# A change to a kernel

A Trainium2 kernel in raw Bass. Each change is traced through the code before it is run; then its result is given, and at the end why.

## The inputs

From the reference program:

~~~python
kernel_name = 'mk_vit_tower_d1_tok_img768_r4_baa32f'
~~~

The reference program's inputs, by name, type and shape:

~~~text
x: float32 [128, 3, 64, 64]
L0_tok_W: float32 [192, 768]
L0_tok_b: float32 [192]
L0_attn_W_attn: float32 [192, 576]
L0_attn_b_attn: float32 [576]
L0_attn_W_proj: float32 [192, 192]
L0_attn_b_proj: float32 [192]
L0_ffn_norm_scale: float32 [192]
L0_ffn_gate_w: float32 [16, 192]
L0_ffn_gate_b: float32 [16]
L0_ffn_mlp1_w: float32 [16, 768, 192]
L0_ffn_mlp1_b: float32 [16, 768]
L0_ffn_mlp2_w: float32 [16, 192, 384]
L0_ffn_mlp2_b: float32 [16, 192]
~~~

## The kernel

This version passes the check below. Parts that the changes do not touch are left out, as marked.

~~~python
import math
from contextlib import ExitStack
import numpy as np
import concourse.bass as bass
from concourse import mybir
ALU = mybir.AluOpType
ACT = mybir.ActivationFunctionType
AX_X = mybir.AxisListType.X
F32 = mybir.dt.float32
BF16 = mybir.dt.bfloat16
I32 = mybir.dt.int32
U32 = mybir.dt.uint32
P = 128
# ... lines 14 to 17 left out
DIM = 192
# ... lines 19 to 28 left out
LIMIT, ALPHA = 7.0, 1.702
# ... lines 30 to 52 left out
GLU_B, LIN_B = 3 * INNER, 3 * INNER + ICH
# ... lines 54 to 81 left out
    put("grow", REGION)
    put("tile", FINAL - 1 - p[:, None])
    put("next", FINAL - p[:, None])
    put("past", -P * (FINAL - 1 - p[:, None]))
    put("row", P - p[:, None])
    put("pad", TOKENS + p[:, None])
    put("before", p[:, None] < p[None, :])
    put("token", p[:, None] + P * np.arange(TILES)[None, :])
    put("tie", (EXPERTS - 1 - np.arange(EXPERTS)[None, :]) / EXPERTS)
    put("owed", ADDS_FROM + 16 * ((p[:, None] + EARLY) // ADDS))
    put("tile_e", EARLY - 1 - p[:, None])
    put("next_e", EARLY - p[:, None])
    put("spot_e", P * (EARLY - 1 - p[:, None]) + P)
    put("heads", p[:, None] + REGION * np.arange(ADDS)[None, :])
    put("owed_e", ADDS_FROM + 16 * (p[:, None] // ADDS))
    return c
def build(nc, x, consts, w_tok, b_tok, w_qkv, b_qkv, w_proj, nscale, w_gate, b_gate,
          w1, b1, w2, b2, out):
    routed = nc.dram_tensor("routed_rows", (SPARE + P, ROW), F32, kind="Internal").ap()
    with ExitStack() as ctx:
        def sb(name, shape, dt=F32):
            return ctx.enter_context(nc.sbuf_tensor(name, shape, dt))
        def bank(name):
            return ctx.enter_context(nc.psum_tensor(name, [P, 512], F32))
        def sem(name):
            return ctx.enter_context(nc.semaphore(name))
        banks = [bank(f"bank{i}") for i in range(8)]
        cst = sb("cst", [P, C_N])
        def const(name, rows=P):
            a, b = C_COLS[name]
            return cst[0:rows, a:b]
        ident = const("ident")
        w1_sb = sb("w1_sb", [P, EXPERTS, W1_N])
        w2_sb = sb("w2_sb", [P, EXPERTS, ICH, DIM])
        wtok_sb = sb("wtok_sb", [P, PCH, DIM])
        wqkv_all = sb("wqkv_sb", [P, 1160])
        wqkv_sb = wqkv_all[0:HALF + 1, 0:6 * DIM].rearrange("p (c f) -> p c f", c=2)
        wproj_sb = sb("wproj_sb", [P, YCH, DIM])
        wgate_sb = sb("wgate_sb", [HALF + 1, 2, EXPERTS])
        b2_sb = sb("b2_sb", [EXPERTS, DIM])
        b1_sb = sb("b1_sb", [2 * ICH * EXPERTS, P])
        btok_bc = sb("btok_bc", [P, DIM])
        nscale_bc, normed = sb("nscale_bc", [P, DIM]), sb("normed", [P, DIM])
        spare_w = sb("spare_w", [P, 1])
        ones_bf = sb("ones_bf", [P, P], BF16)
        before_bf = sb("before_bf", [P, P], BF16)
        token_i, head_i = sb("token_i", [P, TILES], I32), sb("head_i", [P, ADDS], I32)
        zero_row = sb("zero_row", [P, ROW])
        h0 = sb("h0", [P, TILES, DIM])
        base = h0
# ... lines 132 to 137 stand in the diff
        rope_c, rope_s = sb("rope_c", [P, 2 * DIM]), sb("rope_s", [P, 2 * DIM])
        qk = sb("qk", [P, 2 * DIM])
        qT = sb("qT", [HALF, 2, P])
        k_spread_all = sb("k_spread", [P, 2, IMGS, HH * SEQ])
        k_spread = k_spread_all[0:HALF].rearrange("p c i (h k) -> p c (i h k)", h=HH).rearrange(
            "p c (j h i k) -> p c j h i k", j=PAIRS, h=HH, i=2)
        half_s, sc1, sc2, prob = (sb(n, [P, HEADS, SEQ]) for n in ("half_s", "sc1", "sc2", "prob"))
        rmax, rsum, rinv = (sb(n, [P, HEADS]) for n in ("rmax", "rsum", "rinv"))
        rinv_own = sb("rinv_own", [P, 2, HEADS])
        p_pair = sb("p_pair", [P, HEADS, 2, SEQ])
        pT = sb("pT", [P, HEADS, GROUP])
        p_spread = sb("p_spread", [P, HEADS, P])
        yT = sb("yT", [P, YCH, P])
        h1 = sb("h1", [P, DIM])
        stats2, mv2 = sb("stats2", [P, 6]), sb("mv2", [P, 2])
        eps2, power2, ve2, roots = (sb(n, [P, 2]) for n in ("eps2", "power2", "ve2", "roots"))
        gain, shift = sb("gain", [P, 1]), sb("shift", [P, 2])
        packet = [sb(f"packet{i}", [P, ROW]) for i in range(PACKETS)]
        tT = sb("tT", [HALF + 1, 2, P])
        top_v, top_i = sb("top_v", [P, 8]), sb("top_i", [P, 8], U32)
        top_d, top_e, top_w = sb("top_d", [P, TOPK]), sb("top_e", [P, TOPK]), sb("top_w", [P, TOPK])
        esum, einv = sb("esum", [P, 1]), sb("einv", [P, 1])
        onehot = sb("onehot", [P, TOPK, EXPERTS])
        onehot_w = sb("onehot_w", [P, TOPK, EXPERTS])
        onehot_r = sb("onehot_r", [P, TOPK, EXPERTS])
        combT = sb("combT", [EXPERTS, P])
        chosen = sb("chosen", [P, EXPERTS], BF16)
        chosen_before = sb("chosen_before", [P, EXPERTS], BF16)
        place = sb("place", [P, EXPERTS])
        row_i = [sb(f"row_i{i}", [P, TOPK], I32) for i in range(PACKETS)]
        cnt = sb("cnt", [P, EXPERTS])
        cnt_i, cnt_i2 = sb("cnt_i", [P, EXPERTS], I32), sb("cnt_i2", [P, EXPERTS], I32)
        ntile, tend = sb("ntile", [P, EXPERTS]), sb("tend", [P, EXPERTS])
        passed = sb("passed", [P, EXPERTS])
        of_tile = sb("of_tile", [P, 11])
        ends_at = sb("ends_at", [P, EXPERTS])
        key, first, begun, mine = (sb(n, [P, EXPERTS]) for n in ("key", "first", "begun", "mine"))
        inside, at_row, at_mine = (sb(n, [P, EXPERTS]) for n in ("inside", "at_row", "at_mine"))
        left, lefts, numbers = (sb(n, [P, EXPERTS]) for n in ("left", "lefts", "numbers"))
        above, above_n = (a[:, 0:EXPERTS * EXPERTS].rearrange("p (e f) -> p e f", e=EXPERTS) for a in (rope_c, rope_s))
        pad_to = sb("pad_to", [P, SLOTS], I32)
        table_i = sb("table_i", [1, 4, SLOTS], I32)
        ones_f = sb("ones_f", [P, EXPERTS])
        full_i, full_i2 = sb("full_i", [P, EXPERTS], I32), sb("full_i2", [P, EXPERTS], I32)
        full, fend, fjump = sb("full", [P, EXPERTS]), sb("fend", [P, EXPERTS]), sb("fjump", [P, EXPERTS])
        fpassed, fends_at, fjumped = (sb(n, [P, EXPERTS]) for n in ("fpassed", "fends_at", "fjumped"))
        of_early = sb("of_early", [P, 8])
        capped, taken = sb("capped", [P, EXPERTS + 1]), sb("taken", [P, EXPERTS + 1])
        NX = 16
        NY = 8
        rows = [wtok_sb[:].rearrange("p c d -> p (c d)")[:, ROW * i:ROW * (i + 1)] for i in range(5)]
        rows += [x_sb[i][:, 4:6, :].rearrange("p c t -> p (c t)")[:, 0:ROW] for i in range(2)]
        rows += [wproj_sb[:].rearrange("p c d -> p (c d)")[:, ROW * i:ROW * (i + 1)] for i in range(2)]
        rows += [pT[:].rearrange("p h q -> p (h q)")[:, 0:ROW], p_pair[:].rearrange("p h i k -> p (h i k)")[:, 0:ROW]]
        rows += [a[:, 0:ROW] for a in (rope_c, rope_s, qk)]
        rows += [k_spread_all[:, i].rearrange("p i a -> p (i a)")[:, INNER:INNER + ROW] for i in range(2)]
        rT = [sb(f"rT{i}", [P, 2, P]) for i in range(2)]
        w1_now = [sb(f"w1_now{i}", [P, W1_N]) for i in range(2)] + [wqkv_all[:, 0:W1_N]]
        row_w = sb("row_w", [P, NX])
        row_to = sb("row_to", [P, NY], I32)
        gate_act = [k_spread_all[:, b].rearrange("p i a -> p (i a)")[:, 0:INNER] for b in range(2)]
        lin = [v_sb[:, b, 0:INNER] for b in range(2)]
        act_sb = [p_spread[:, ICH * b:ICH * (b + 1), :] for b in range(4)]
        y_out = [x_sb[b // 2][:, 2 * (b % 2):2 * (b % 2) + 2, :].rearrange("p c t -> p (c t)")[:, 0:DIM]
                 for b in range(4)]
        y_out += [a[:].rearrange("p h k -> p (h k)") for a in (half_s, sc1, sc2, prob)]
        ps_e, ps_b = banks[0][:, 0:DIM], banks[0][:, 256:256 + DIM]
        ps_qk = banks[1][:, 0:2 * DIM]
        def turned(b, a, rows=HALF):
            return banks[b][0:rows, a:a + 2 * P].rearrange("p (c t) -> p c t", c=2)
        ps_yT = banks[2][:, 0:YCH * P].rearrange("p (c t) -> p c t", c=YCH)
        ps_r, ps_cnt = banks[2][:, 384:384 + EXPERTS], banks[2][:, 416:416 + EXPERTS]
        ps_qT, ps_g = turned(3, 0), banks[3][:, 256:256 + EXPERTS]
        ps_kT = turned(4, 0)
        ps_v, ps_p = banks[5][:, 0:DIM], banks[5][:, 256:256 + DIM]
        ps_xT, ps_tT = turned(6, 0), turned(6, 256)
        ps_s, ps_cT = banks[7][:, 0:HEADS * GROUP], banks[7][0:EXPERTS, 384:384 + P]
        ps_b_late, ps_r_late, ps_cnt_late = banks[6][:, 0:DIM], banks[5][:, 0:EXPERTS], banks[5][:, 32:32 + EXPERTS]
        ps_full, ps_etab = banks[2][:, 432:432 + EXPERTS], banks[4][0:1, 256:256 + 4 * EARLY]
        ps_r_drain, ps_cT_drain = banks[1][:, 0:EXPERTS], banks[6][0:EXPERTS, 0:P]
        ps_tab, ps_valid = banks[7][0:1, 0:4 * FINAL], banks[7][:, 384:384 + FINAL]
        ps_b1 = banks[4][:, 0:2 * ICH * EXPERTS]
        ps_glu, ps_lin = [banks[0], banks[1]], [banks[2], banks[3]]
        ps_rT, ps_rT_early = [turned(4, 0, P), turned(5, 0, P)], [turned(b, a, P) for b in (4, 2) for a in (0, 256)]
        ps_yo = [banks[6][:, 0:DIM], banks[7][:, 0:DIM]]
        consts_in, wtok_in, wqkv_in, wsmall_in = sem("consts_in"), sem("wtok_in"), sem("wqkv_in"), sem("wsmall_in")
        btok_in = sem("btok_in")
        x_in = [sem("x_in0"), sem("x_in1")]
# ... lines 226 to 232 stand in the diff
                 "ve2_ready roots_ready base_ready gain_ready shift_ready normed_ready t_row_ready t_turned "
                 "tT_ready gated top_v_ready top_i_ready top_d_ready top_e_ready einv_ready top_w_ready "
                 "onehot_ready onehot_w_ready comb_ready token_ready chosen_ready ranked comb_turned "
                 "combT_ready b2_done base_full place_ready onehot_r_ready row_i_ready "
                 "chosen_before_ready").split()
        s = {n: sem(n) for n in names}
        scattered = [sem(f"scattered{i}") for i in range(PACKETS)]
        early_counted, early_step, early_turned, early_ready = (
            sem(n) for n in ("early_counted", "early_step", "early_turned", "early_ready"))
        counted, table_step, table_turned, pad_to_ready, table_ready, heads_out = (
            sem(n) for n in ("counted", "table_step", "table_turned", "pad_to_ready", "table_ready", "heads_out"))
        rows_in = [sem(f"rows_in{i}") for i in range(NX)]
        r_names = ("rows_turned rT_ready w1_ready noted first_done gate_ready lin_ready clip_ready act_ready "
                   "experts_done row_to_ready y_out_ready").split()
        r = {n: sem("r_" + n) for n in r_names}
        added = [sem(f"r_added{i}") for i in range(ADDS)]
        def wait(eng, semaphore, count):
            if not (isinstance(count, int) and count <= 0):
                eng.wait_ge(semaphore, count)
        def rows_out(t, buf):
            return (t - buf) * 16 * TOPK // PACKETS
        def alone(eng):
            eng.nop(nofuse=True)
        def unrolled(stages, tiles, step):
            for n in range(tiles + stages - 1):
                step(lambda k: n - k if 0 <= n - k < tiles else None,
                     lambda k, back=0: min(max(n - back - k + 1, 0), tiles), n)
        def bias_of(t):
            return ps_b_late if t >= TILES - 3 else ps_b
        def ranks_of(t):
            return ps_r_late if t >= TILES - 2 else ps_r_drain if t >= TILES - 5 else ps_r
        def turned_weights_of(t):
            return ps_cT_drain if TILES - 5 <= t < TILES - 3 else ps_cT
        def pipeline(eng, stages, tiles, step, unroll, looped=None, begin=0):
            first = -(-stages // unroll) * unroll
            last = first + ((looped or tiles) - first) // unroll * unroll
            def written_out(n):
                step(lambda k: n - k if 0 <= n - k < tiles else None,
                     lambda k, back=0: min(max(n - back - k + 1, 0), tiles), n)
            for n in range(begin, first):
                written_out(n)
            with eng.Fori(first, last - unroll + 1, unroll) as n0:
                for u in range(unroll):
                    step(lambda k: n0 + (u - k), lambda k, back=0: n0 + (u - k + 1 - back), u)
            for n in range(last, tiles + stages - 1):
                written_out(n)
        def owed_to(j, buf):
            if isinstance(j, int):
                return ADDS_FROM + 16 * (j // ADDS + 1) if j >= 0 else 0
            return (j - buf % ADDS) * (16 // ADDS) + (ADDS_FROM + 16)
# ... lines 283 to 288 left out
        def slots_of(pair, n):
            if pair is None:
# ... lines 291 to 295 left out
        def _(sp):
# ... lines 297 to 309 left out
            def load_x(t, buf):
                wait(sp, s["embedded"], t - 1)
# ... lines 312 to 349 left out
            sp.wait_ge(s["embedded"], TILES)
# ... lines 351 to 373 left out
        def _(pe):
# ... lines 375 to 378 left out
            def embed(t, buf, loads):
# ... lines 380 to 382 left out
                last.then_inc(s["embedded"], 1)
# ... lines 384 to 399 left out
            def qk_product(t):
                pe.wait_ge(s["xnT_ready"], t + 1)
# ... lines 402 to 507 left out
            def drain_turn(t):
                bank_free(("tT_ready", t), ("xnT_ready", TILES), ("combT_ready", min(t - 1, TILES - 3)))
# ... lines 510 to 513 left out
            def drain_bias(t):
                bank_free(("base_full", t), ("h0_ready", TILES))
# ... lines 516 to 564 left out
            def step(tile, seen, n):
# ... lines 566 to 568 left out
                if 1 < n < FILLING:
                    bank_free(("h0_ready", n))
                    embed(n, par, 16 * (n // 2 + 1))
                if tile(1) is not None:
                    bank_free(("xnT_ready", seen(1, 1)), ("tT_ready", seen(5, 1)))
                    turn_halves(tile(1), ps_xT, xn, "xn_ready", "xn_turned")
                if tile(2) is not None:
# ... lines 576 to 579 left out
                if tile(5) is not None:
                    bank_free(("tT_ready", seen(5, 1)), ("xnT_ready", seen(1)))
# ... lines 582 to 587 left out
                if tile(1) is not None:
                    bank_free(("rope_s_ready", seen(1, 1)))
                    qk_product(tile(1))
                if tile(6) is not None:
# ... lines 592 to 600 left out
                if tile(4) is not None:
                    bank_free(("h1_ready", seen(4, 1)), ("v_ready", seen(1, 1)))
                    project(tile(4))
                if tile(0) is not None and n >= FILLING:
                    t = tile(0)
                    bank_free(("h0_ready", seen(0, 1)), ("base_full", seen(6, 1)))
                    embed(t, par, 16 * (t // 2 + 1))
                if n == 0:
                    embed(0, 0, 16)
                    bank_free(("h0_ready", 1))
# ... lines 611 to 618 left out
                if tile(5) is not None:
                    bank_free(("top_i_ready", seen(5, 1)), ("qT_ready", seen(2)))
                    gate(tile(5))
                if tile(2) is not None:
                    bank_free(("sc1_ready", seen(2, 1)), ("combT_ready", seen(6)))
                    scores(tile(2))
                if tile(6) is not None:
                    bank_free(("base_full", seen(6, 1)), ("h0_ready", seen(0)))
# ... lines 627 to 633 left out
                if tile(1) is not None:
                    bank_free(("v_ready", seen(1, 1)), ("h1_ready", seen(4)))
                    v_product(tile(1))
                if tile(3) is not None:
# ... lines 638 to 679 left out
        def _(act):
# ... lines 681 to 689 left out
            def spread_keys(t):
                act.wait_ge(s["k_turned"], t + 1)
                wait(act, s["scores_done"], t)
                for h in range(HH):
                    last = nc.scalar.activation(
                        k_spread[:, :, :, h], ps_kT.rearrange("p c (j i k) -> p c j i k", j=PAIRS, i=2),
                        ACT.Copy, scale=const("head", HALF)[:, h:h + 1])
# ... lines 697 to 704 left out
            def gate(j, buf):
# ... lines 706 to 708 left out
                for c in range(ICH):
                    a = c * P
                    last = nc.scalar.activation(gate_act[b][:, a:a + P], ps_glu[b][:, a:a + P], ACT.Silu,
                                                bias=weights_of(j, buf)[:, GLU_B + c:GLU_B + c + 1], scale=ALPHA)
# ... lines 713 to 723 left out
            def note_weight(j, buf, expert):
                wait(act, r["y_out_ready"], j - NX + 1)
                nc.scalar.activation(row_w[:, buf:buf + 1], rows[buf][:, bass.ds(expert + W_AT, 1)], ACT.Copy,
                                     scale=1.0 / ALPHA).then_inc(r["noted"], 1)
# ... lines 728 to 734 left out
            def step(tile, seen, n):
                if tile(3) is not None:
# ... lines 737 to 741 left out
                if tile(1) is not None:
                    move(tile(1), xnT[0:HALF], ps_xT, "xn_turned", "v_done", "xnT_ready")
                if tile(2) is not None:
# ... lines 745 to 750 left out
                def turn_t():
                    if tile(5) is not None:
# ... lines 753 to 755 left out
                def turn_comb():
                    if tile(6) is not None:
                        move(tile(6), combT[:], turned_weights_of(tile(6)), "comb_turned", "b2_done", "combT_ready")
                if n <= TILES:
                    turn_t()
                    if tile(4) is not None:
                        turn_y(tile(4))
                    if tile(2) is not None:
                        spread_keys(tile(2))
                    turn_comb()
                    if tile(3) is not None:
                        spread_probs(tile(3))
                elif n == TILES + 1:
                    turn_y(last - 2)
                    turn_t()
                    spread_keys(last)
                    spread_probs(last - 1)
                    turn_comb()
                elif n == TILES + 2:
                    turn_y(last - 1)
                    turn_t()
                    spread_probs(last)
                    turn_y(last)
                    turn_comb()
                else:
                    turn_t()
                    turn_comb()
                    if n == TILES + 4:
                        act.wait_ge(s["proj_done"], TILES)
                        turned_early(1)
                        early[2] = expert_of(2)
                        copy_w1(2, 2, early[2])
                if tile(4) is not None:
                    t = tile(4)
                    act.wait_ge(s["shift_ready"], t + 1)
                    act.wait_ge(s["gain_ready"], t + 1)
                    wait(act, s["t_row_ready"], t)
                    nc.scalar.activation(normed[:], h1[:], ACT.Identity, bias=shift[:, 0:1], scale=roots[:, 0:1]
                                         ).then_inc(s["normed_ready"], 1)
                    nc.scalar.activation(h0[:, t, :], h1[:], ACT.Identity, bias=shift[:, 1:2], scale=gain[:]
                                         ).then_inc(s["base_ready"], 1)
                if n == TILES + 2:
                    act.wait_ge(early_ready, 1)
                    act.wait_ge(setup_dve, 5)
                    act.wait_ge(experts_in, 16 * LOADS_E * EXPERTS)
                    for j in range(2):
                        early[j] = expert_of(j)
                        copy_w1(j, j, early[j])
                if tile(5) is not None:
                    t = tile(5)
# ... lines 806 to 811 stand in the diff
                    nc.scalar.activation(spare_w[:], spare_w[:], ACT.Silu)
                    for j in range(3, EARLY):
                        early[j] = expert_of(j)
            unrolled(STAGES, TILES, step)
            gate(0, 0)
            copy_w1(3, 3, early[3])
            gate(1, 1)
            copy_w1(4, 4, early[4])
            gate(2, 2)
            copy_w1(5, 5, early[5])
            turned_early(2)
            gate(3, 3)
            for j in range(EARLY):
                note_weight(j, j, early[j])
            gate(4, 4)
            gate(5, 5)
            act.wait_ge(table_ready, 1)
            new = [(j, j) for j in (EARLY, EARLY + 1)]
            experts = [expert_of(j) for j, buf in new]
            for at, e in zip(new, experts):
                copy_w1(*at, e)
            for at in new:
                turned_rows(*at)
            for at, e in zip(new, experts):
                note_weight(*at, e)
            def r_step(pair, seen, n):
                new, old = slots_of(pair(0), n), slots_of(pair(1), n - 1)
                experts = [act.value_load(table_i[0:1, 0, bass.ds(j, 1)], min_val=0, max_val=EXPERTS - 1)
                           for j, buf in new]
                for at in old[0:1]:
                    gate(*at)
                for at, e in list(zip(new, experts))[0:1 if old else 2]:
                    copy_w1(*at, e)
                for at in new:
                    turned_rows(*at)
                for at in old[1:2]:
                    gate(*at)
                if old:
                    for at, e in list(zip(new, experts))[1:2]:
                        copy_w1(*at, e)
                for at, e in zip(new, experts):
                    note_weight(*at, e)
            pipeline(act, R_STAGES, R_PAIRS, r_step, NX // 2, SLOTS // 2, EARLY_PAIRS + 1)
        @block.vector
        def _(dve):
            V = nc.vector
            V.memset(chosen_before[:], 0.0).then_inc(s["chosen_before_ready"], 1)
            dve.wait_ge(setup_pool, 3)
            dve.wait_ge(consts_in, 16)
            V.tensor_copy(before_bf[:], const("before")).then_inc(setup_dve, 1)
            V.tensor_copy(head_i[:], const("heads"))
            V.tensor_copy(token_i[:], const("token")).then_inc(setup_dve, 1)
            pke = [P, TOPK, EXPERTS]
            phk = [P, HEADS, SEQ]
            def h0_of(t):
                return h0[:, bass.ds(t, 1), :].rearrange("p a d -> p (a d)")
            def scale_norm():
                dve.wait_ge(wsmall_in, 16 * 6)
                V.tensor_scalar(nscale_bc[:], nscale_bc[:], T_SCALE, None, ALU.mult).then_inc(setup_dve, 1)
                dve.wait_ge(setup_dve, 3)
            def embed_add(t):
                dve.wait_ge(s["embedded"], t + 1)
                if t == 0:
                    dve.wait_ge(btok_in, 16)
                V.tensor_tensor(h0_of(t), ps_e, btok_bc[:], ALU.add).then_inc(s["h0_ready"], 1)
            def embed_stats(t):
                dve.wait_ge(s["h0_ready"], t + 1)
                alone(dve)
                V.bn_stats(stats1[:], h0_of(t)).then_inc(s["stats1_ready"], 1)
            def embed_aggr(t):
# ... lines 882 to 892 stand in the diff
                cos = const("cos").unsqueeze(1).to_broadcast([P, 2 * HEADS, HD])
                sin = const("sin").rearrange("p (f u) -> p f u", u=2).unsqueeze(1).to_broadcast(
                    [P, 2 * HEADS, HD // 2, 2])
                V.tensor_tensor(rope_c[:].rearrange("p (h d) -> p h d", d=HD),
                                ps_qk.rearrange("p (h d) -> p h d", d=HD), cos, ALU.mult
                                ).then_inc(s["rope_c_ready"], 1)
                V.tensor_tensor(rope_s[:].rearrange("p (h f u) -> p h f u", h=2 * HEADS, u=2),
                                view[:, :, :, ::-1], sin, ALU.mult).then_inc(s["rope_s_ready"], 1)
            def rope_add(t):
                dve.wait_ge(s["rope_s_ready"], t + 1)
                wait(dve, s["k_turned"], t)
                V.tensor_tensor(qk[:], rope_c[:], rope_s[:], ALU.add).then_inc(s["qk_ready"], 1)
            def score_first(t):
                dve.wait_ge(s["scores_done"], t + 1)
                of_pair = ps_s.rearrange("p (h i k) -> p h i k", h=HEADS, i=2)
                V.scalar_tensor_tensor(half_s[:], of_pair[:, :, 0], const("own")[:, 0:1],
                                       const("causal").unsqueeze(1).to_broadcast(phk), ALU.mult, ALU.add
                                       ).then_inc(s["half_s_ready"], 1)
            def score_second(t):
                of_pair = ps_s.rearrange("p (h i k) -> p h i k", h=HEADS, i=2)
                dve.wait_ge(s["half_s_ready"], t + 1)
                V.scalar_tensor_tensor(sc1[:], of_pair[:, :, 1], const("own")[:, 1:2], half_s[:], ALU.mult, ALU.add
                                       ).then_inc(s["sc1_ready"], 1)
            def score_max(t):
                dve.wait_ge(s["sc1_ready"], t + 1)
                V.tensor_reduce(rmax[:], sc1[:], AX_X, ALU.max).then_inc(s["rmax_ready"], 1)
            def score_minus_max(t):
                dve.wait_ge(s["rmax_ready"], t + 1)
                wait(dve, s["prob_ready"], t)
                V.tensor_tensor(sc2[:], sc1[:], rmax[:].unsqueeze(2).to_broadcast(phk), ALU.subtract
                                ).then_inc(s["sc2_ready"], 1)
            def prob_sum(t):
                dve.wait_ge(s["prob_ready"], t + 1)
                V.tensor_reduce(rsum[:], prob[:], AX_X, ALU.add).then_inc(s["rsum_ready"], 1)
            def prob_inverse(t):
                dve.wait_ge(s["rsum_ready"], t + 1)
                V.reciprocal(rinv[:], rsum[:]).then_inc(s["rinv_done"], 1)
            def prob_inverse_own(t):
                dve.wait_ge(s["rinv_done"], t + 1)
                wait(dve, s["p_pair_ready"], 2 * t)
                V.tensor_tensor(rinv_own[:], rinv[:].unsqueeze(1).to_broadcast([P, 2, HEADS]),
                                const("odd").unsqueeze(2).to_broadcast([P, 2, HEADS]), ALU.mult
                                ).then_inc(s["rinv_ready"], 1)
            def normalise(t):
                dve.wait_ge(s["rinv_ready"], t + 1)
                for i in range(2):
                    V.tensor_tensor(p_pair[:, :, i], prob[:], rinv_own[:, i].unsqueeze(2).to_broadcast(phk), ALU.mult
                                    ).then_inc(s["p_pair_ready"], 1)
            def turn_probs(t):
                dve.wait_ge(s["p_pair_ready"], 2 * (t + 1))
# ... lines 943 to 945 left out
            def attn_add(t):
# ... lines 947 to 949 left out
                V.tensor_tensor(h1[:], ps_p, h0_of(t), ALU.add).then_inc(s["h1_ready"], 1)
# ... lines 951 to 958 left out
            def norm2(t):
                dve.wait_ge(s["normed_ready"], t + 1)
                wait(dve, scattered[t % PACKETS], rows_out(t, t % PACKETS))
                V.tensor_tensor(packet[t % PACKETS][:, 0:DIM], normed[:], nscale_bc[:], ALU.mult
# ... lines 963 to 967 left out
            def top_index(t):
# ... lines 969 to 972 left out
                V.tensor_scalar(top_d[:], top_v[:, 0:TOPK], top_v[:, 0:1], None, ALU.subtract
# ... lines 974 to 987 left out
            def top_weights(t):
                dve.wait_ge(s["einv_ready"], t + 1)
                V.tensor_scalar(top_w[:], top_e[:], einv[:], None, ALU.mult).then_inc(s["top_w_ready"], 1)
            def weigh_experts(t):
                dve.wait_ge(s["top_w_ready"], t + 1)
                V.tensor_tensor(onehot_w[:], onehot[:], top_w[:].unsqueeze(2).to_broadcast(pke), ALU.mult
# ... lines 994 to 1008 left out
            def place_chosen(t):
                dve.wait_ge(s["place_ready"], t + 1)
                V.tensor_tensor(onehot_r[:], onehot[:], place[:].unsqueeze(1).to_broadcast(pke), ALU.mult
# ... lines 1012 to 1034 left out
            def product(j, buf):
# ... lines 1036 to 1039 left out
                V.scalar_tensor_tensor(act_sb[buf % 4].rearrange("p c t -> p (c t)"), gate_act[b], SILU_LIMIT, lin[b],
                                       ALU.min, ALU.mult).then_inc(r["act_ready"], 1)
            def weigh(j, buf):
# ... lines 1043 to 1048 left out
                V.tensor_scalar(y_out[buf % NY], ps_yo[buf % 2], row_w[:, buf:buf + 1], None, ALU.mult
# ... lines 1050 to 1057 left out
            def early_counts():
# ... lines 1059 to 1064 left out
                etab(3, V.tensor_tensor_scan, fend[:], ones_f[:], full[:], 0.0, ALU.mult, ALU.add)
                etab(3, V.tensor_scalar, fjump[:], full[:], -float(P), float(REGION), ALU.mult, ALU.add)
                etab(4, V.tensor_scalar, fpassed[:], fend[:], const("tile_e"), None, ALU.is_le)
                etab(4, V.tensor_scalar, fends_at[:], fend[:], const("next_e"), None, ALU.is_equal)
                etab(4, V.tensor_scalar, capped[:, 1:EXPERTS + 1], fend[:], float(EARLY), float(P), ALU.min, ALU.mult)
                assert early_made[0] == EARLY_SOON
            def early_table():
                etab(6, V.tensor_tensor, fjumped[:], fpassed[:], fjump[:], ALU.mult)
                etab(6, V.tensor_reduce, e_column[4], fpassed[:], AX_X, ALU.add)
                etab(7, V.tensor_reduce, e_column[7], fends_at[:], AX_X, ALU.max)
                etab(8, V.tensor_tensor, taken[:, 0:EXPERTS], capped[:, 1:EXPERTS + 1], capped[:, 0:EXPERTS], ALU.subtract)
                etab(9, V.tensor_reduce, e_column[5], fjumped[:], AX_X, ALU.add)
                etab(10, V.tensor_scalar, e_column[0], e_column[4], float(EXPERTS - 1), None, ALU.min)
                etab(11, V.scalar_tensor_tensor, e_column[2], e_column[7], 16.0, const("owed_e"), ALU.mult, ALU.add)
# ... lines 1079 to 1085 left out
            def first_biases():
# ... lines 1087 to 1089 left out
                V.tensor_scalar(w1_sb[:, :, GLU_B:GLU_B + ICH], b1_now[:, :, 0], ALPHA, None, ALU.mult).then_inc(setup_dve, 1)
                V.tensor_scalar(w1_sb[:, :, LIN_B:LIN_B + ICH], b1_now[:, :, 1], 1.0, None, ALU.add).then_inc(setup_dve, 1)
            def step(tile, seen, n):
                def at(stage, work, *buf):
                    if tile(stage) is not None:
                        work(tile(stage), *buf)
                if n < FILLING:
                    at(0, embed_add)
                    at(0, embed_stats)
                    at(0, embed_aggr)
                at(6, mark_experts)
                at(6, choose_experts)
                at(3, prob_sum)
                at(6, top_weights)
                at(3, prob_inverse)
                at(3, prob_inverse_own)
                at(6, weigh_experts)
                if n >= TILES:
                    at(3, normalise)
                at(6, combine)
                at(6, note_token)
                at(1, rope_products)
                at(3, turn_probs)
                if n == TILES + 1:
                    early_counts()
                if n > TILES + 1:
                    at(6, place_all)
                    at(6, place_chosen)
                    at(6, place_sum)
                if n == TILES + 2:
                    early_table()
                if n < TILES + 3:
                    at(4, attn_add)
                    at(4, attn_stats)
                    if n < TILES + 2:
                        at(6, place_all)
                    at(4, attn_aggr)
                at(1, rope_add)
                if n < TILES + 2:
                    at(6, place_chosen)
                    at(6, place_sum)
                if n == TILES + 2:
                    early_done()
                    first_biases()
                    at(4, norm2)
                    attn_add(TILES - 1)
                    attn_stats(TILES - 1)
                    attn_aggr(TILES - 1)
                if n >= FILLING:
                    at(0, embed_add)
                    at(0, embed_stats)
                at(5, top_max)
                if n >= FILLING:
                    at(0, embed_aggr)
                at(5, top_index)
                at(2, score_first)
                at(2, score_second)
# ... lines 1147 to 1153 stand in the diff
                if n < TILES + STAGES - 2:
                    at(6, add_bias)
            unrolled(STAGES, TILES, step)
            made = [0]
            def tab(needs, op, *args):
                if needs:
                    dve.wait_ge(table_step, needs)
                op(*args).then_inc(table_step, 1)
                made[0] += 1
            column = [of_tile[:, i:i + 1] for i in range(11)]
            pee = [P, EXPERTS, EXPERTS]
            linear(0, 0)
            dve.wait_ge(counted, 1)
            tab(0, V.scalar_tensor_tensor, cnt_i[:], ps_cnt_late, float(P - 1), taken[:, 0:EXPERTS], ALU.add, ALU.subtract)
            tab(0, V.tensor_tensor, cnt[:, 0:EXPERTS], ps_cnt_late, taken[:, 0:EXPERTS], ALU.subtract)
            tab(1, V.tensor_scalar, cnt_i2[:], cnt_i[:], P.bit_length() - 1, None, ALU.logical_shift_right)
            tab(2, V.tensor_tensor, key[:], cnt[:, 0:EXPERTS], const("tie"), ALU.add)
            tab(3, V.tensor_copy, ntile[:], cnt_i2[:])
            tab(4, V.tensor_tensor, above, key[:].unsqueeze(1).to_broadcast(pee), key[:].unsqueeze(2).to_broadcast(pee), ALU.is_ge)
            tab(6, V.tensor_tensor, above_n, above, ntile[:].unsqueeze(1).to_broadcast(pee), ALU.mult)
            tab(7, V.tensor_reduce, tend[:], above_n, AX_X, ALU.add)
            tab(8, V.tensor_tensor, first[:], tend[:], ntile[:], ALU.subtract)
            tab(8, V.tensor_scalar, passed[:], tend[:], const("tile"), None, ALU.is_le)
            tab(8, V.tensor_scalar, ends_at[:], tend[:], const("next"), None, ALU.is_equal)
            tab(9, V.tensor_scalar, begun[:], first[:], const("tile"), None, ALU.is_le)
            tab(9, V.tensor_scalar, inside[:], first[:], -float(P), const("past"), ALU.mult, ALU.subtract)
            tab(12, V.tensor_tensor, mine[:], begun[:], passed[:], ALU.subtract)
            tab(13, V.scalar_tensor_tensor, at_row[:], inside[:], -float(P), const("region"), ALU.add, ALU.add)
            tab(13, V.tensor_tensor, left[:], cnt[:, 0:EXPERTS], inside[:], ALU.subtract)
            linear(1, 1)
            product(0, 0)
            tab(15, V.tensor_tensor, at_row[:], at_row[:], taken[:, 0:EXPERTS], ALU.add)
            tab(17, V.tensor_tensor, at_mine[:], at_row[:], mine[:], ALU.mult)
            tab(17, V.tensor_tensor, lefts[:], left[:], mine[:], ALU.mult)
            tab(17, V.tensor_tensor, numbers[:], const("expert"), mine[:], ALU.mult)
            tab(11, V.tensor_reduce, column[7], ends_at[:], AX_X, ALU.max)
            tab(14, V.tensor_reduce, column[5], mine[:], AX_X, ALU.add)
            tab(18, V.tensor_reduce, column[4], at_mine[:], AX_X, ALU.add)
            tab(19, V.tensor_reduce, column[3], lefts[:], AX_X, ALU.add)
            tab(20, V.tensor_reduce, column[0], numbers[:], AX_X, ALU.add)
            tab(22, V.scalar_tensor_tensor, column[9], column[5], 0.5, column[7], ALU.is_lt, ALU.max)
            tab(24, V.scalar_tensor_tensor, column[1], column[3], float(P), column[4], ALU.min, ALU.add)
            tab(26, V.scalar_tensor_tensor, column[2], column[9], 16.0, const("owed"), ALU.mult, ALU.add)
            tab(28, V.tensor_scalar, column[10], column[2], -16.0, None, ALU.add)
            assert made[0] == TABLE_STEPS
            add_bias(TILES - 1)
            product(1, 1)
            dve.wait_ge(table_turned, 1)
            V.tensor_copy(table_i[:, :, EARLY:SLOTS], ps_tab.rearrange("p (a j) -> p a j", a=4)).then_inc(table_ready, 1)
            V.tensor_scalar(pad_to[:, EARLY:SLOTS], ps_valid, const("row"), const("pad"), ALU.is_lt, ALU.mult
# ... lines 1204 to 1214 left out
            for j in range(2, EARLY):
                weigh(j, j)
            dve.wait_ge(table_ready, 1)
            dve.wait_ge(pad_to_ready, 1)
            def r_step(pair, seen, n):
                for at in slots_of(pair(1), n - 1):
                    linear(*at)
                    product(*at)
                for at in [] if isinstance(pair(2), int) and pair(2) < EARLY_PAIRS else slots_of(pair(2), n - 2):
                    weigh(*at)
            pipeline(dve, R_STAGES, R_PAIRS, r_step, NX // 2, SLOTS // 2, EARLY_PAIRS + 1)
        @block.gpsimd
        def _(pool):
            G = nc.gpsimd
            G.memset(ones_bf[:], 1.0).then_inc(setup_pool, 1)
            G.memset(zero_row[:], 0.0).then_inc(setup_pool, 1)
            G.memset(capped[:, 0:1], 0.0)
            G.memset(taken[:, EXPERTS:EXPERTS + 1], 0.0)
            for buf in packet:
                G.memset(buf[:], 0.0)
            G.memset(p_spread[:], 0.0)
            G.memset(v_sb[:, :, DIM + 1:V_N], 0.0)
            G.memset(v_sb[:, :, DIM:DIM + 1], 1.0)
            G.memset(spare_w[:], 0.0)
            G.memset(eps2[:, 0:1], T_EPS)
            G.memset(eps2[:, 1:2], EPS)
            G.memset(power2[:], -0.5)
            G.memset(ones_f[:], 1.0).then_inc(setup_pool, 1)
            pool.wait_ge(setup_pool, 3)
            def scatter(t, k0, k1):
                buf = t % PACKETS
                pool.wait_ge(s["row_i_ready"], t + 1)
                pool.wait_ge(s["comb_ready"], t + 1)
                pool.wait_ge(s["token_ready"], t + 1)
                alone(pool)
                for k in range(k0, k1):
                    G.indirect_dma_start(out=routed, out_offset=bass.IndirectOffsetOnAxis(
                        ap=row_i[t % PACKETS][:, k:k + 1].bitcast(U32), axis=0),
                        in_=packet[buf][:], in_offset=None).then_inc(scattered[buf], 16)
            def clear_head(i):
                pool.wait_ge(setup_dve, 3)
                alone(pool)
                G.indirect_dma_start(out=routed, out_offset=bass.IndirectOffsetOnAxis(
                    ap=head_i[:, i:i + 1].bitcast(U32), axis=0),
                    in_=zero_row[:], in_offset=None).then_inc(added[i], 16)
            def embed_root(t):
                pool.wait_ge(s["mv1_ready"], t + 1)
                alone(pool)
                G.tensor_scalar(ve1[:], mv1[:, 1:2], 1.0, EPS, ALU.mult, ALU.add).then_inc(s["ve1_ready"], 1)
# ... lines 1264 to 1269 stand in the diff
                G.tensor_tensor(ve2[:], mv2[:, 1:2].to_broadcast([P, 2]), eps2[:], ALU.add).then_inc(s["ve2_ready"], 1)
                pool.wait_ge(s["ve2_ready"], t + 1)
                wait(pool, s["normed_ready"], t)
                wait(pool, s["base_ready"], t)
                G.tensor_tensor(roots[:], ve2[:], power2[:], ALU.pow).then_inc(s["roots_ready"], 1)
                pool.wait_ge(s["roots_ready"], t + 1)
                G.tensor_scalar(gain[:], roots[:, 1:2], 1.0, None, ALU.add).then_inc(s["gain_ready"], 1)
                G.tensor_scalar(shift[:], roots[:], mv2[:, 0:1], -1.0, ALU.mult, ALU.mult).then_inc(s["shift_ready"], 1)
            def normalise(t):
                pool.wait_ge(s["rinv_ready"], t + 1)
                wait(pool, s["pT_ready"], t)
                for i in range(2):
                    G.tensor_tensor(p_pair[:, :, i], prob[:], rinv_own[:, i].unsqueeze(2).to_broadcast(
                        [P, HEADS, SEQ]), ALU.mult).then_inc(s["p_pair_ready"], 1)
            def step(tile, seen, n):
                late, now = n - STAGES, n - STAGES + 1
                drained = n > TILES + 2
                if tile(3) is not None and n < TILES:
                    normalise(tile(3))
                if 0 <= late and not drained:
                    scatter(late, 2, TOPK)
                if tile(4) is not None:
                    attn_roots(tile(4))
                if tile(0) is not None:
                    embed_root(tile(0))
                if 2 <= n < 2 + ADDS:
                    clear_head(n - 2)
                if 0 <= now and not drained:
                    pool.wait_ge(s["pv_done"], tile(3) + 1)
                    scatter(now, 0, 2)
                if n == TILES + 3:
                    scatter(late, 2, TOPK)
                if drained:
                    scatter(now, 0, TOPK)
            unrolled(STAGES, TILES, step)
            pool.wait_ge(base_out, 16 * TILES)
            pool.wait_ge(dump_out, 16)
            pool.wait_ge(table_ready, 1)
            def r_step(tile, seen, n):
                if tile(2) is not None:
                    j, b = tile(2), (n - 2) % NX
                    known = isinstance(j, int)
                    if not (known and j == EARLY):
                        if b % ADDS > 0:
                            owed = pool.value_load(table_i[0:1, 2, bass.ds(j, 1)], min_val=ADDS_FROM, max_val=16 * SLOTS)
                        if b % ADDS < ADDS - 1 and not (known and j < ADDS):
                            owed_wrap = pool.value_load(table_i[0:1, 3, bass.ds(j, 1)], min_val=ADDS_FROM, max_val=16 * SLOTS)
                        alone(pool)
                    pool.wait_ge(r["row_to_ready"], j + 1)
# ... lines 1319 to 1328 left out
                    G.indirect_dma_start(out=out, out_offset=bass.IndirectOffsetOnAxis(
# ... lines 1330 to 1375 left out
~~~

## The check

Each version is built for the chip and then run in the instruction-level simulator with its race detector on. The run must end, and the outputs must be finite and agree with the reference within bounds. A version can fail by a data race, a semaphore race, a deadlock, NaN or inf, wrong values, a read of memory that it has not written, or a refusal by the build. The simulator fills memory that was never written with NaN and refuses most reads of bytes that still belong to an earlier tile.

## Change 1, to the kernel above

~~~diff
--- before.py
+++ after.py
@@ -132,6 +132,7 @@
         v_sb = sb("v_sb", [P, 2, 2 * DIM])
         x_sb = [sb(f"x_sb{i}", [P, PCH, P]) for i in range(2)]
         stats1, mv1, ve1, rstd1 = sb("stats1", [P, 6]), sb("mv1", [P, 2]), sb("ve1", [P, 1]), sb("rstd1", [P, 1])
+        shift1 = sb("shift1", [P, 1])
         xn = sb("xn", [P, DIM])
         xnT_all = sb("xnT", [P, 2, P])
         xnT = xnT_all[0:HALF + 1]
@@ -226,7 +227,7 @@
         experts_in, base_out, dump_out = sem("experts_in"), sem("base_out"), sem("dump_out")
         b1_turned = sem("b1_turned")
         setup_pool, setup_dve, setup_act = sem("setup_pool"), sem("setup_dve"), sem("setup_act")
-        names = ("embedded h0_ready stats1_ready mv1_ready ve1_ready rstd1_ready xn_ready xn_turned xnT_ready "
+        names = ("embedded h0_ready stats1_ready mv1_ready ve1_ready rstd1_ready shift1_ready xn_ready xn_turned xnT_ready "
                  "qk_done v_done rope_c_ready rope_s_ready qk_ready v_ready q_turned k_turned qT_ready k_spread_ready scores_done "
                  "half_s_ready sc1_ready rmax_ready sc2_ready prob_ready rsum_ready rinv_done rinv_ready p_pair_ready pT_ready "
                  "p_spread_ready pv_done yT_ready proj_done h1_ready stats2_ready mv2_ready "
@@ -806,6 +807,13 @@
                     act.wait_ge(s["top_d_ready"], t + 1)
                     wait(act, s["top_w_ready"], t)
                     nc.scalar.activation(top_e[:], top_d[:], ACT.Exp, accum_out=esum[:]).then_inc(s["top_e_ready"], 1)
+                if tile(0) is not None:
+                    t = tile(0)
+                    act.wait_ge(s["rstd1_ready"], t + 1)
+                    act.wait_ge(s["shift1_ready"], t + 1)
+                    wait(act, s["xn_turned"], t)
+                    nc.scalar.activation(xn[:], h0[:, t, :], ACT.Identity, bias=shift1[:], scale=rstd1[:]
+                                         ).then_inc(s["xn_ready"], 1)
                 if n == TILES + 3:
                     turned_early(0)
                 if n == TILES + 4:
@@ -882,11 +890,6 @@
                 dve.wait_ge(s["stats1_ready"], t + 1)
                 alone(dve)
                 V.bn_aggr(mv1[:], stats1[:]).then_inc(s["mv1_ready"], 1)
-            def norm(t):
-                dve.wait_ge(s["rstd1_ready"], t + 1)
-                wait(dve, s["xn_turned"], t)
-                V.tensor_scalar(xn[:], h0_of(t), mv1[:, 0:1], rstd1[:], ALU.subtract, ALU.mult
-                                ).then_inc(s["xn_ready"], 1)
             def rope_products(t):
                 dve.wait_ge(s["qk_done"], t + 1)
                 view = ps_qk.rearrange("p (h f u) -> p h f u", h=2 * HEADS, u=2)
@@ -1147,7 +1150,6 @@
                 at(2, score_max)
                 if n != TILES + 2:
                     at(4, norm2)
-                at(0, norm)
                 at(2, score_minus_max)
                 if n == 1:
                     scale_norm()
@@ -1264,6 +1266,8 @@
                 pool.wait_ge(s["ve1_ready"], t + 1)
                 wait(pool, s["xn_ready"], t)
                 G.tensor_tensor(rstd1[:], ve1[:], power2[:, 0:1], ALU.pow).then_inc(s["rstd1_ready"], 1)
+                pool.wait_ge(s["rstd1_ready"], t + 1)
+                G.tensor_scalar(shift1[:], rstd1[:], mv1[:, 0:1], -1.0, ALU.mult, ALU.mult).then_inc(s["shift1_ready"], 1)
             def attn_roots(t):
                 pool.wait_ge(s["mv2_ready"], t + 1)
                 alone(pool)
~~~

### Trace

1. Hunks in order.
 - SBUF gains `shift1` [P,1] fp32, 4 bytes per partition.
 - `names` gains semaphore `shift1_ready`.
 - ACT `step` gains, for tile 0, the write of `xn` from `h0[:, t, :]` with `bias=shift1[:]` and `scale=rstd1[:]`. It waits on `rstd1_ready`, `shift1_ready` and `xn_turned`, and increments `xn_ready`.
 - DVE loses `norm`: its read of `mv1`, `rstd1` and `h0`, its write of `xn`, its wait on `rstd1_ready` ≥ t+1, and its wait on `xn_turned`.
 - DVE `step` loses `at(0, norm)`.
 - Pool `embed_root` gains a wait on `rstd1_ready` and a write of `shift1` that reads `rstd1` and `mv1`.

2. Legality and arithmetic. The new activation computes `func(scale*in + bias)`, and the Trainium skill's ScalarE page allows [128,1] pointer operands for both. `shift1 = rstd1 * mean * -1`, so `xn = h0*rstd1 - mean*rstd1`, equal to the old `(h0 - mean) * rstd1` up to rounding. The Pool instruction has only SBUF operands: `rstd1[:]` [P,1], scalar `mv1[:, 0:1]`, immediate -1.0. `t` is a Python integer, because `unrolled` drives the ACT step, so `h0[:, t, :]` is a static slice. Values are not at risk here.

3. First writers of the new reads. At t=0 Pool waits for `mv1_ready` ≥ 1, writes `ve1`, waits for `ve1_ready` ≥ 1, writes `rstd1`, waits for `rstd1_ready` ≥ 1 and writes `shift1`. ACT waits for both `rstd1_ready` ≥ 1 and `shift1_ready` ≥ 1. `h0` tile 0 comes from DVE with `h0_ready`; DVE waits for that before `bn_stats`, then the stats and aggr semaphores lead to Pool and to ACT. Every byte read by ACT is written and ordered.

4. Are `rstd1` and `shift1` overwritten too early? For t=1 Pool runs `wait(pool, s["xn_ready"], t)`, that is `xn_ready` ≥ 1, before the new `rstd1` and so before the new `shift1`. The increment of `xn_ready` now sits on ACT's activation, which read both. `ve1` of tile 1 is written after Pool waited for `rstd1_ready` ≥ 1, which covers its last reader. `xn` itself is protected by `xn_turned` ≥ t on ACT. These four buffers close.

5. Deadlock question: can ACT's late placement form a cycle? ACT step 0 waits for `shift1_ready` ≥ 1, which needs Pool `embed_root(0)`, which needs DVE `bn_aggr` of tile 0, which needs PE `embed(0)`. None needs ACT's later work. In a middle step n, ACT reaches the new block after `normed` and `top_e` of that step. Pool's `attn_roots(n-4)` precedes `embed_root(n)` and needs `mv2_ready` from DVE's `attn_aggr`, which comes before DVE's score work. PE turns tile n in step n+1, after this block. At the last tile, t = TILES-1, the same shape holds. The printed lines show no cycle.

6. The removed block took a wait with it: `dve.wait_ge(s["rstd1_ready"], t + 1)`. What else did it order? `embed_aggr(t)` is wholly visible: `dve.wait_ge(s["stats1_ready"], t + 1)`, `alone(dve)`, `V.bn_aggr(mv1[:], stats1[:])`. It has no wait on any reader of `mv1`. There is one `mv1` buffer. Its Pool readers are `ve1` (column 1) and, new, `shift1` (column 0). Formerly DVE's `norm(t)` waited for `rstd1_ready` ≥ t+1, which follows the `ve1` read, and stood on the DVE queue before `embed_aggr(t+1)`. That order is gone.

7. Does something else on DVE restore it? For n ≥ FILLING, `embed_aggr(n)` stands after `rope_products(n-1)`, which waits for `qk_done` ≥ n. The product waits for `xnT_ready` ≥ n, which ACT gives after `xn_turned` ≥ n. That needs `xn_ready` ≥ n, and this needs `shift1_ready` ≥ n. Pool has then finished both `mv1` reads of tile n-1. The steady part closes.

8. For n < FILLING the order differs: `embed_add`, `embed_stats` and `embed_aggr` open the step, before `rope_products`. FILLING's value is left out. Yet PE embeds tiles `1 < n < FILLING` in one branch and `n >= FILLING` in another, and at `n == 0` runs `embed(0, 0, 16)` followed by `bank_free(("h0_ready", 1))`, which is the shape of a second embed for tile 1. So tile 1 belongs to the filling phase, and FILLING is at least 2.

9. DVE by hand. Step 0: add(0), stats(0), aggr(0) giving `mv1_ready` = 1; with `norm` gone, no stage-0 wait on Pool remains, and stages 1 to 6 have no tile. Step 1: `embed_add(1)` waits for `embedded` ≥ 2, `embed_stats(1)` for `h0_ready` ≥ 2, `embed_aggr(1)` for `stats1_ready` ≥ 2, then it writes `mv1`. Only afterwards comes `rope_products(0)`.

10. Does `embedded` ≥ 2 carry Pool's progress? PE's visible conditions for that early embed are x loads and `h0_ready` ≥ 1, a DVE semaphore. The turn of `xn` tile 0 comes in PE step 1, after step 0's embed. For tile 2, if it is within FILLING, `embed(2)` waits for `h0_ready` ≥ 2 and stands before `turn_halves(1)`, so again tile 1's `xn_ready` is not implied. The body of `embed` is partly left out, but its inputs are x and `wtok`, with nothing to do with `mv1`. The x loader waits on `embedded` only.

11. Therefore DVE's `bn_aggr(mv1)` for tile 1 and Pool's reads of `mv1` for tile 0 have no ordering. The `ve1` read starts at `mv1_ready` ≥ 1. The `shift1` read comes after two further Pool instructions with semaphore waits, so its window is long. DVE needs just an add and a stats in between. The engines run unsynchronised except through semaphores, as the Trainium skill's architecture page states. `alone(dve)` is only a nop, and it waits on no Pool count.

12. Weighing. Operands, first writes, `xn`, `rstd1` and `shift1` reuse, and progress all hold. The fault is the write-after-read on `mv1` in the filling steps, present on the first trip and unordered on every schedule. Wrong mean values could follow from it, but the race detector should report the unordered pair first. The forecast is a data race on `mv1` between DVE `bn_aggr` of tile 1 and the Pool reads of tile 0.

Verdict before the run: it fails with a data race (chance of passing: 5 in 100).

### Result

The version failed with a data race.

~~~text
RaceCondition: Single-core race (core 0)
WRITE(mv1) without proper synchronization with prior op READ(mv1) which is Pool instruction #22, but this WRITE is only synchronized with Pool instructions through #20.
Prior Instruction I-10105 :  PL TensorScalarPtr out=[dt.float32@ve1_set:[[1, 128], [1, 1]]] in=[dt.float32@mv1_set+1:[[2, 128], [1, 1]], 1, 0.00001] op0=AluOpType.mult reverse0=False op1=AluOpType.add reverse1=False apply_transpose=False is_tensor_scalar_addr=False is_scalar_tensor_tensor=False is_tensor_tensor_scan=False negate_second_output=False  update:S[ve1_ready]++1
Current Instruction I-7851 : DVE BNStatsAggregate out=[dt.float32@mv1_set:[[2, 128], [1, 2]]] in=[dt.float32@stats1_set:[[6, 128], [1, 6]]]  update:S[mv1_ready]++1
~~~

## Trying a fix

Steps 6 to 11 found this fault: the DVE write is `embed_aggr`'s `bn_aggr`, and Pool #22 is the `ve1` read of `mv1`. DVE is synchronized only through Pool #20. The repair must order each rewrite after `shift1`, the last Pool reader, as well.

~~~diff
--- before.py
+++ after.py
@@ -889,4 +889,5 @@
             def embed_aggr(t):
                 dve.wait_ge(s["stats1_ready"], t + 1)
+                wait(dve, s["shift1_ready"], t)
                 alone(dve)
                 V.bn_aggr(mv1[:], stats1[:]).then_inc(s["mv1_ready"], 1)
~~~

Before tile t's `bn_aggr`, DVE now waits until Pool has completed `shift1` of tile t-1; Pool's own waits place the `ve1` read before that, so both readers are covered. The new risk is a deadlock, but `embed_root(t-1)` needs `mv1_ready` of t and `xn_ready` of t-1, both from earlier steps. The next `shift1_ready` increment follows this wait. A hidden race in left-out lines remains possible, though unlikely. Chance of passing: 90 in 100.

The patched version passed the check.

The run confirms the cause and the one-line patch in the simulator; the patched version was not run on a chip. The patch cures the fault, and the move of `xn` to ACT stays. In the filling steps it makes DVE's next `bn_aggr` wait for Pool's root chain; for later tiles step 7's chain, parts of which are left out, already ordered the pair. A second `mv1` buffer, with its reuse guarded, would be another place to mend.

## Why change 1 failed

Engines are ordered only by semaphores, as the Trainium skill's architecture page states. Before the change, `norm(t)` stood on the DVE queue before `embed_aggr(t+1)`, and its wait for `rstd1_ready` ≥ t+1 came after Pool's only `mv1` read. A chip is exposed too: Pool could take the next tile's variance or mean. No run here shows such wrong values.

The trace in hindsight. The forecast was right, and by the real cause. Step 6 decided it by asking what else the removed `rstd1_ready` wait ordered; steps 9 and 11 ran it to the pair.

Step 11 is false in "The `shift1` read comes after two further Pool instructions": between the `ve1` and `shift1` instructions stands one compute instruction, `rstd1`.

Steps 7, 8 and 10 rested on left-out lines: the bodies of `turn_halves` and `move`, the rest of `qk_product`, the value of FILLING, part of the body of `embed` and most of the x loader. The result settles that no hidden wait orders the `ve1` read. The message does not reach the `shift1` read, which is later on the same queue and equally uncovered; the wait in the patched version covers both.

To carry over. When an instruction moves from one engine to another, list what its removed waits protected for later instructions on the old queue, especially reuse of a single buffer that a third engine reads. Test the start-up steps separately where their order differs from the steady part.
